# Layer-norm moments of both layers moved in between the next block's copies, with scratch output in p0 instead of s1

A Trainium2 kernel in raw Bass, reviewed for correctness before it was run.

## The reference

~~~python
import numpy as np
import jax
import jax.numpy as jnp
def _softmax(x, axis=-1):
    return jax.nn.softmax(x, axis=axis)
def _gelu(x):
    return jax.nn.gelu(x, approximate=True)
def _silu(x):
    return jax.nn.silu(x)
def _sigmoid(x):
    return jax.nn.sigmoid(x)
def _layernorm(x, axis=-1, eps=1e-05):
    m = jnp.mean(x, axis=axis, keepdims=True)
    v = jnp.var(x, axis=axis, keepdims=True)
    return (x - m) / jnp.sqrt(v + eps)
def _scatter_add(tgt, idx, src, axis=0):
    return tgt.at[idx].add(src)
def _segment_sum(src, seg, n):
    return jax.ops.segment_sum(src, seg, n)
kernel_name = 'mk_adj_resnorm_d2_adj_r2_33b544'
def setup_inputs(seed: int=0):
    np.random.seed(seed)
    _w = jnp.asarray
    def _rec_inputs():
        import jax
        import jax.numpy as jnp
        _gk = jax.random.key(seed)
        x = -0.000929 + 1 * jax.random.normal(jax.random.fold_in(_gk, 1), (8192, 128), jnp.float32)
        _a = jax.random.bernoulli(jax.random.fold_in(_gk, 2), 0.000244141, (8192, 8192))
        _a = jnp.logical_or(_a, jnp.swapaxes(_a, -1, -2))
        _a = jnp.logical_or(_a, jnp.eye(8192, dtype=bool))
        _af = _a.astype(jnp.float32)
        _af = _af * jax.random.uniform(jax.random.fold_in(_gk, 3), (8192, 8192), jnp.float32, 0.05, 1)
        adj = _af
        return (x, adj)
    x, adj = _rec_inputs()
    def _L0_gnn_setup():
        import jax, jax.numpy as jnp
        import numpy as np
        N = 4096
        IN_DIM = 128
        OUT_DIM = 128
        key = jax.random.key(seed)
        k1, k2, k3, k4 = jax.random.split(key, 4)
        X = jax.random.normal(k1, (N, IN_DIM), dtype=jnp.float32)
        A = jax.random.uniform(k2, (N, N), dtype=jnp.float32)
        limit = float(np.sqrt(6.0 / (IN_DIM + OUT_DIM)))
        W = jax.random.uniform(k3, (OUT_DIM, IN_DIM), dtype=jnp.float32, minval=-limit, maxval=limit)
        b = jnp.zeros((OUT_DIM,), dtype=jnp.float32)
        return {'X': X, 'A': A, 'W': W, 'b': b}
    _L0_gnn_all = _L0_gnn_setup()
    _L0_gnn_in = {k: v for k, v in _L0_gnn_all.items() if k in ('W', 'b')}
    del _L0_gnn_all
    def _L1_gnn_setup():
        import jax, jax.numpy as jnp
        import numpy as np
        N = 8192
        F_IN = 128
        F_OUT = 128
        K = 3
        key = jax.random.key(seed)
        k1, k2, k3 = jax.random.split(key, 3)
        x = jax.random.normal(k1, (N, F_IN), dtype=jnp.float32)
        L_tilde = jax.random.normal(k2, (N, N), dtype=jnp.float32) / jnp.sqrt(jnp.float32(N))
        weight = jax.random.normal(k3, (K, F_IN, F_OUT), dtype=jnp.float32) * (1.0 / np.sqrt(F_IN))
        bias = jnp.zeros((F_OUT,), dtype=jnp.float32)
        return {'x': x, 'L_tilde': L_tilde, 'weight': weight, 'bias': bias}
    _L1_gnn_all = _L1_gnn_setup()
    _L1_gnn_in = {k: v for k, v in _L1_gnn_all.items() if k in ('weight', 'bias')}
    del _L1_gnn_all
    return {'x': x, 'adj': adj, 'L0_gnn_W': _L0_gnn_in['W'], 'L0_gnn_b': _L0_gnn_in['b'], 'L1_gnn_weight': _L1_gnn_in['weight'], 'L1_gnn_bias': _L1_gnn_in['bias']}
def reference(x, adj, L0_gnn_W, L0_gnn_b, L1_gnn_weight, L1_gnn_bias):
    import jax
    import jax.numpy as jnp
    def _L0_gnn_ref(X, A, W, b):
        import jax, jax.numpy as jnp
        import numpy as np
        N = 4096
        IN_DIM = 128
        OUT_DIM = 128
        A_hat = A + jnp.eye(A.shape[0], dtype=A.dtype)
        degree = A_hat.sum(axis=1)
        d_inv_sqrt = degree ** (-0.5)
        d_inv_sqrt = jnp.where(jnp.isinf(d_inv_sqrt), 0.0, d_inv_sqrt)
        A_norm = d_inv_sqrt[:, None] * A_hat * d_inv_sqrt[None, :]
        h = A_norm @ X
        return h @ W.T + b
    def _L1_gnn_ref(x, L_tilde, weight, bias):
        import jax, jax.numpy as jnp
        import numpy as np
        N = 8192
        F_IN = 128
        F_OUT = 128
        K = 3
        T_prev = x
        T_curr = L_tilde @ x
        out = T_prev @ weight[0]
        if K > 1:
            out = out + T_curr @ weight[1]
        for k in range(2, K):
            T_next = 2.0 * (L_tilde @ T_curr) - T_prev
            out = out + T_next @ weight[k]
            T_prev, T_curr = (T_curr, T_next)
        return out + bias
    x = _layernorm(x + _L0_gnn_ref(x, adj, L0_gnn_W, L0_gnn_b), axis=-1)
    x = _layernorm(x + _L1_gnn_ref(x, adj, L1_gnn_weight, L1_gnn_bias), axis=-1)
    return x
_drawn_inputs = setup_inputs
def setup_inputs(seed=0):
    import zlib
    import numpy as np
    out = dict(_drawn_inputs(seed))
    spreads = {'L0_gnn_b': (0.0, 0.1), 'L1_gnn_bias': (0.0, 0.335)}
    factors = {}
    for name, (base, spread) in spreads.items():
        noise = np.random.default_rng([zlib.crc32(name.encode()), seed]).standard_normal(out[name].shape)
        drawn = base * np.exp(spread * noise) if base else spread * noise
        out[name] = jnp.asarray(drawn.astype(out[name].dtype))
    for name, factor in factors.items():
        out[name] = (out[name] * factor).astype(out[name].dtype)
    return out
~~~

## The kernel before

This version passed the check below.

Parts that the change does not touch are left out, as marked.

~~~python
from contextlib import ExitStack
import concourse.bass as bass
from concourse import mybir
ALU = mybir.AluOpType
ACT = mybir.ActivationFunctionType
AX_X = mybir.AxisListType.X
F32 = mybir.dt.float32
F32R = mybir.dt.float32r
BF16 = mybir.dt.bfloat16
P = 128
Q = 32
NQ = P // Q
BLK = 1024
HALF = 512
CH = BLK // P
COLS_Q = BLK // NQ
GR = HALF // Q
TILE = HALF * BLK // P
STRIPS = HALF // P
DMAS = 4
COLS_T = COLS_Q // 2
GC = 2
NG = CH // GC
GSZ = GC * HALF
LN_EPS = 1e-5
def tri(n):
    return n * (n + 1) // 2
def build(nc, x, adj, w0, b0, w1, b1, out):
    N, D = x.shape
    NB = N // BLK
    assert D == P and adj.shape[0] == N and NB >= 2 * STRIPS and NB % 2 == 0
    WITH = tri(NB)
    STRICT = tri(NB - 1)
    def q_1(i, j): return tri(i - 2) + (i - 1) + j
    def q_2(r, m): return STRICT + tri(r) + m
    def q_3(i, j): return STRICT + WITH + tri(i) + j
    def q_4(r, m): return STRICT + 2 * WITH + tri(r) + m
    def a_1(i, j): return q_1(i, j)
    def a_2(r, m): return STRICT + tri(r) + m
    def a_3(i, j): return STRICT + WITH + tri(i - 1) + j
    def a_4(r, m): return 2 * STRICT + WITH + tri(r) + m
    def b_2(r, m): return tri(r - 1) + m
    def b_3(i, j): return STRICT + tri(i) + j
    MID = NB // 2
    with ExitStack() as ctx:
        def sb(name, shape, dt=F32):
            return ctx.enter_context(nc.sbuf_tensor(name, shape, dt))
        def ps(name, shape):
            return ctx.enter_context(nc.psum_tensor(name, shape, F32))
        def sem(name):
            return ctx.enter_context(nc.semaphore(name))
# ... lines 52 to 146 left out
        DVE_CONST = 4 + NQ + NQ + 2
# ... lines 148 to 172 left out
        def _(sp):
# ... lines 174 to 177 left out
            def free(semaphore, count):
                if not isinstance(count, int) or count > 0:
                    alone(sp.wait_ge(semaphore, count))
            def tile(t, i, j, q):
                free(nat_free[t], q)
                for a in range(NQ):
                    src = adj[bass.ds(i * BLK, BLK), bass.ds(j * BLK + a * COLS_Q + t * COLS_T, COLS_T)]
                    dst = nat[t][Q * a:Q * a + Q, :].rearrange("r (g c) -> r g c", g=2 * GR)
                    sp.dma_start(dst, src.rearrange("(g r) c -> r g c", r=Q)).then_inc(tile_in[t], 16)
# ... lines 187 to 189 left out
            def strips(h, i, j, count):
                free(strips_free[h], count)
                for s in range(STRIPS):
                    src = adj[bass.ds(i * BLK + h * HALF + s * P, P), bass.ds(j * BLK, BLK)]
                    sp.dma_start(strip_of(h, s), src).then_inc(strips_in[h], 16)
            def row_1(i, more=None, strips_left=False):
                if more is None:
                    with sp.Fori(0, i) as m:
                        for t in range(2):
                            tile(t, i, m, q_1(i, m))
                            strips(t, i, NB - 1 - m, NB * i + m)
                    if strips_left:
                        with sp.Fori(0, NB - 2 * i) as e:
                            for h in range(2):
                                strips(h, i, i + e, NB * i + i + e)
                else:
                    with sp.Fori(0, more) as m:
                        square(i, m, q_1(i, m))
# ... lines 208 to 213 left out
            with sp.Fori(1, NB) as j:
                for h in range(2):
                    strips(h, 0, j, j)
            row_1(1, strips_left=True)
            with sp.Fori(2, MID) as i:
                row_1(i, strips_left=True)
            row_1(MID)
            with sp.Fori(0, NB - MID - 1) as k:
                row_1(MID + 1 + k, 2 * k + 2)
            with sp.Fori(0, NB) as r:
                with sp.Fori(0, r + 1) as m:
                    square(NB - 1 - r, NB - 1 - m, q_2(r, m))
            with sp.Fori(0, NB) as i:
                with sp.Fori(0, i + 1) as j:
                    square(i, j, q_3(i, j))
            with sp.Fori(0, NB) as r:
                with sp.Fori(0, r + 1) as m:
                    square(NB - 1 - r, NB - 1 - m, q_4(r, m))
        @block.gpsimd
        def _(pool):
            nc.gpsimd.memset(ident[:], 0.0).then_inc(pool_const, 1)
            nc.gpsimd.memset(neg_half[:], -0.5).then_inc(pool_const, 1)
            pool.wait_ge(pool_const, 2)
            nc.gpsimd.affine_select(out=ident[:], in_=ident[:], compare_op=ALU.not_equal, fill=1.0, base=0,
                                    pattern=[[-1, P]], channel_multiplier=1).then_inc(pool_const, 1)
            def load_x(i):
                for a in range(NQ):
                    dst = xrow[Q * a:Q * a + Q, :].rearrange("c (b d) -> c b d", b=CH)
                    pool.dma_start(dst, node_rows(x, i, a)).then_inc(xrow_in, 16)
            def power(dst, src, signal):
                nc.gpsimd.tensor_tensor(dst[:], src[:], neg_half[:], ALU.pow).then_inc(signal, 1)
            def low_group(q, h, g, first=False):
                pool.wait_ge(high_set, 2 * NG * q + NG * h + g + 1)
                if not (first and h == 0 and g < 2):
                    pool.wait_ge(used, 2 * NG * q + NG * h + g - 1)
                nc.gpsimd.tensor_tensor(low[g % 2][:], at[g][:], high[g][:].bitcast(F32), ALU.subtract).then_inc(low_pool, 1)
            def low_half(w_h, w_l, src, row, half, w_high, w_low, blocks):
                alone(pool.wait_ge(w_high, 2 * blocks + half + 1))
                part_ = slice(half * HALF, (half + 1) * HALF)
                nc.gpsimd.tensor_tensor(w_l[:, part_], halfof(src, row, half), w_h[:, part_].bitcast(F32),
                                        ALU.subtract).then_inc(w_low, 1)
            def low_block(q, row, a=None, b=None, first=False):
                for t in range(2):
                    if a is not None:
                        low_half(wa_h, wa_l, dx_t, row, t, wa_high, wa_low, a)
                    if b is not None:
                        low_half(wb_h, wb_l, x1, row, t, wb_high, wb_low, b)
                    low_group(q, t, 1, first)
                    low_group(q, t, 3)
            load_x(0)
            pool.wait_ge(safe_set, 1)
            power(root, safe, root_set)
            pool.wait_ge(dx_set, 1)
            load_x(1)
            low_block(0, 0, a=0, first=True)
            pool.wait_ge(safe_set, 2)
            power(root, safe, root_set)
            def row_1(i, more):
                alone(pool.wait_ge(dx_set, i))
                load_x(i)
                with pool.Fori(0, more if more is not None else i) as j:
                    low_block(q_1(i, j), j, a=a_1(i, j))
                if more is not None:
                    with pool.Fori(0, NB - i) as m:
                        low_block(q_1(i, more + m), i - 1 - m, a=a_1(i, more + m))
                pool.wait_ge(safe_set, i + 1)
                power(root, safe, root_set)
            with pool.Fori(2, MID + 1) as i:
                row_1(i, None)
            with pool.Fori(0, NB - MID - 1) as k:
                row_1(MID + 1 + k, 2 * k + 2)
            def power_norm(rows):
                pool.wait_ge(var_set, rows + 1)
                power(rstd, var, root_set)
                pool.wait_ge(root_set, NB + rows + 1)
                nc.gpsimd.tensor_tensor(shift[:], mean[:], rstd[:], ALU.mult).then_inc(rstd_set, 1)
            def bias_x(r):
                pool.wait_ge(xrow_in, 16 * NQ * (NB + r + 1))
                nc.gpsimd.tensor_tensor(per_chunk(xrow[:]), per_chunk(xrow[:]), over_chunks(bias0[:]),
                                        ALU.add).then_inc(xb_set, 1)
            pool.wait_ge(dx_set, NB)
            load_x(NB - 1)
            low_block(q_2(0, 0), NB - 1, a=a_2(0, 0))
            pool.wait_ge(const_in, 16 * 4)
            bias_x(0)
            power_norm(0)
            pool.wait_ge(z_set, 1)
            load_x(NB - 2)
            low_block(q_2(1, 0), NB - 1, a=a_2(1, 0), b=b_2(1, 0))
            low_block(q_2(1, 1), NB - 2, a=a_2(1, 1))
            bias_x(1)
            with pool.Fori(2, NB) as r:
                low_block(q_2(r, 0), NB - 1, a=a_2(r, 0), b=b_2(r, 0))
                power_norm(r - 1)
                alone(pool.wait_ge(z_set, r))
                load_x(NB - 1 - r)
                with pool.Fori(1, r) as m:
                    low_block(q_2(r, m), NB - 1 - m, a=a_2(r, m), b=b_2(r, m))
                low_block(q_2(r, r), NB - 1 - r, a=a_2(r, r))
                bias_x(r)
            power_norm(NB - 1)
            low_block(q_3(0, 0), 0, b=b_3(0, 0))
            low_block(q_3(1, 0), 0, a=a_3(1, 0), b=b_3(1, 0))
            low_block(q_3(1, 1), 1, b=b_3(1, 1))
            with pool.Fori(2, NB) as i:
                with pool.Fori(0, i) as j:
                    low_block(q_3(i, j), j, a=a_3(i, j), b=b_3(i, j))
                low_block(q_3(i, i), i, b=b_3(i, i))
            low_block(q_4(0, 0), NB - 1, a=a_4(0, 0))
            with pool.Fori(1, NB) as r:
                low_block(q_4(r, 0), NB - 1, a=a_4(r, 0))
                power_norm(NB + r - 1)
                with pool.Fori(1, r + 1) as m:
                    low_block(q_4(r, m), NB - 1 - m, a=a_4(r, m))
            power_norm(2 * NB - 1)
        @block.scalar
        def _(act):
            def copy(dst, src):
                return nc.scalar.activation(dst, src, ACT.Copy)
            def high_group(q, h, g, first=False):
                act.wait_ge(turned, 2 * NG * q + NG * h + g + 1)
                if h == 1 or not first:
                    act.wait_ge(used, 2 * NG * q + NG * (h - 1) + g + 1)
                copy(high[g][:], at[g][:]).then_inc(high_set, 1)
            def high_half(w_h, src, row, t, w_high, last):
                if last is not None:
                    act.wait_ge(used, 2 * NG * last + NG * (t + 1))
                part_ = slice(t * HALF, (t + 1) * HALF)
                copy(w_h[:, part_], halfof(src, row, t)).then_inc(w_high, 1)
            def high_block(q, row, a=None, b=None, first=False, between=None, beside=None):
                for t in range(2):
                    if a is not None:
                        high_half(wa_h, dx_t, row, t, wa_high, a if a is not False else None)
                    if b is not None:
                        high_half(wb_h, x1, row, t, wb_high, b if b is not False else None)
                    for g in range(NG):
                        high_group(q, t, g, first)
                        if beside is not None:
                            beside(t, g)
                        if (t, g) == (0, 1) and between is not None:
                            between(0)
                            between(1)
                    act.sem_inc(nat_free[t], 1)
            ups = up_sum[:].rearrange("p (s j) -> p s j", j=NB)
            def strip(h, s, j, count):
                if s == 0:
                    act.wait_ge(strips_in[h], 16 * DMAS * (count + 1))
                summed = nc.scalar.activation(strip_of(h, s), strip_of(h, s), ACT.Copy,
                                              accum_out=ups[:, STRIPS * h + s, bass.ds(j, 1)])
                if s == STRIPS - 1:
                    summed.then_inc(strips_free[h], 1)
            def strips(j, count):
                for h in range(2):
                    for s in range(STRIPS):
                        strip(h, s, j, count)
            def take_h(i, h):
                act.wait_ge(used, 2 * NG * q_1(i, i) - 1 + h)
                copy(halfof(part, i, h), acc_a[:, h]).then_inc(a_taken[h], 1)
            def row_1(i, more=None, strips_left=False):
                act.wait_ge(sums_set, i)
                copy(ups[:, :, bass.ds(i - 1, 1)], zero_s[:].unsqueeze(2)).then_inc(up_zeroed, 1)
                first = isinstance(i, int) and i == 1
                def block_1(place, j, beside=None):
                    q = q_1(i, place)
                    high_block(q, j, a=False if first else q - 1, first=first, beside=beside)
                def pair(m, place, j):
                    block_1(place, j, beside=lambda t, g: strip(t, g, NB - 1 - m, NB * i + m))
                if first:
                    act.wait_ge(dx_set, 1)
                    pair(0, 0, 0)
                elif more is None:
                    with act.Fori(0, i) as m:
                        act.wait_ge(dx_set, m + 1)
                        pair(m, m, m)
                else:
                    with act.Fori(0, more) as m:
                        block_1(m, m)
# ... lines 391 to 395 left out
                        strips(i + e, NB * i + i + e)
                with act.Fori(0, i):
                    for h in range(2):
                        act.sem_inc(strips_in[h], 16 * DMAS)
                        act.sem_inc(strips_free[h], 1)
                take_h(i, 0)
                take_h(i, 1)
            act.wait_ge(dve_const, DVE_CONST)
            with act.Fori(0, NB) as j:
                strips(j, j)
            row_1(1, strips_left=True)
            with act.Fori(2, MID) as i:
                row_1(i, strips_left=True)
            row_1(MID)
            with act.Fori(0, NB - MID - 1) as k:
                row_1(MID + 1 + k, 2 * k + 2)
            def features(t, b):
                return t[:, b * P:(b + 1) * P]
            def moments(rows):
                for b in range(CH):
                    summed = nc.scalar.activation(features(s1, b), features(z, b), ACT.Copy, accum_out=sums[:, b:b + 1])
                summed.then_inc(sum_set, 1)
                act.wait_ge(sum_set, rows + 1)
                nc.scalar.activation(mean[:], sums[:], ACT.Copy, scale=-1.0 / D).then_inc(mean_set, 1)
                act.wait_ge(mean_set, rows + 1)
                for b in range(CH):
                    summed = nc.scalar.activation(features(s1, b), features(z, b), ACT.Square, bias=mean[:, b:b + 1],
                                                  accum_out=squares[:, b:b + 1])
                summed.then_inc(square_set, 1)
                act.wait_ge(square_set, rows + 1)
                nc.scalar.activation(var[:], squares[:], ACT.Copy, scale=1.0 / D, bias=LN_EPS).then_inc(var_set, 1)
            def scale(rows, dst, signal):
                act.wait_ge(rstd_set, rows + 1)
                for b in range(CH):
                    scaled = nc.scalar.activation(dst(b), features(z, b), ACT.Identity, scale=rstd[:, b:b + 1],
                                                  bias=shift[:, b:b + 1])
                scaled.then_inc(signal, 1)
            def norm_0(r):
                act.wait_ge(z_set, r + 1)
                moments(r)
                scale(r, lambda b: x1[:, bass.ds((NB - 1 - r) * BLK + b * P, P)], x1_set)
            def take_b(r, h):
                act.wait_ge(p0_set, 2 * r + h + 1)
                copy(halfof(part, NB - 1 - r, h), acc_b[:, h]).then_inc(b_taken[h], 1)
            act.wait_ge(dx_set, NB)
            high_block(q_2(0, 0), NB - 1, a=q_2(0, 0) - 1)
            norm_0(0)
            act.wait_ge(x1_set, 1)
            high_block(q_2(1, 0), NB - 1, a=q_2(1, 0) - 1, b=False)
            high_block(q_2(1, 1), NB - 2, a=q_2(1, 1) - 1)
            with act.Fori(2, NB) as r:
                high_block(q_2(r, 0), NB - 1, a=q_2(r, 0) - 1, b=q_2(r, 0) - 2, between=lambda h: take_b(r - 1, h))
                norm_0(r - 1)
                with act.Fori(1, r) as m:
                    act.wait_ge(x1_set, m + 1)
                    high_block(q_2(r, m), NB - 1 - m, a=q_2(r, m) - 1, b=q_2(r, m) - 1)
                high_block(q_2(r, r), NB - 1 - r, a=q_2(r, r) - 1)
            take_b(NB - 1, 0)
            take_b(NB - 1, 1)
            norm_0(NB - 1)
            def take_t(i):
                act.wait_ge(t_ps, i + 1)
                copy(blockof(dx_t, i), s0[:]).then_inc(t_set, 1)
                act.wait_ge(t_set, i + 1)
            def take_u(i, h):
                act.wait_ge(p0_set, 2 * NB + 2 * i + h + 1)
                copy(halfof(part, i, h), acc_a[:, h]).then_inc(a_taken[h], 1)
            act.wait_ge(x1_set, NB)
            high_block(q_3(0, 0), 0, b=q_3(0, 0) - 2)
            take_t(0)
            high_block(q_3(1, 0), 0, a=q_3(1, 0) - 2, b=q_3(1, 0) - 1)
            high_block(q_3(1, 1), 1, b=q_3(1, 1) - 1)
            with act.Fori(2, NB) as i:
                high_block(q_3(i, 0), 0, a=q_3(i, 0) - 2, b=q_3(i, 0) - 1, between=lambda h: take_u(i - 1, h))
                take_t(i - 1)
                with act.Fori(1, i) as j:
                    high_block(q_3(i, j), j, a=q_3(i, j) - 1, b=q_3(i, j) - 1)
                high_block(q_3(i, i), i, b=q_3(i, i) - 1)
            take_u(NB - 1, 0)
            take_u(NB - 1, 1)
            take_t(NB - 1)
            def stage_rows(r):
                if not isinstance(r, int):
                    act.wait_ge(out_ps, r)
                copy(xrow[:], blockof(x1, NB - 1 - r)).then_inc(rows_set, 1)
                copy(trow[:], blockof(dx_t, NB - 1 - r)).then_inc(rows_set, 1)
            def take_rows(r):
                act.wait_ge(rows_ps, 2 * r + 1)
                copy(xrow[:], s0[:]).then_inc(p12_set, 1)
                act.wait_ge(rows_ps, 2 * r + 2)
                copy(trow[:], s1[:]).then_inc(p12_set, 1)
            def store(r):
                scale(NB + r, lambda b: features(z, b), y_set)
                act.wait_ge(y_set, r + 1)
                for a in range(NQ):
                    src = z[Q * a:Q * a + Q, :].rearrange("c (b d) -> c b d", b=CH)
                    act.dma_start(node_rows(out, NB - 1 - r, a), src).then_inc(y_out, 16)
            def moments_1(r):
                act.wait_ge(s0_read, NB + r + 1)
                moments(NB + r)
            act.wait_ge(z_set, NB)
            high_block(q_4(0, 0), NB - 1, a=q_4(0, 0) - 2)
            stage_rows(0)
            take_rows(0)
            with act.Fori(1, NB) as r:
                high_block(q_4(r, 0), NB - 1, a=q_4(r, 0) - 1)
                moments_1(r - 1)
                stage_rows(r)
                store(r - 1)
                with act.Fori(1, r + 1) as m:
                    high_block(q_4(r, m), NB - 1 - m, a=q_4(r, m) - 1)
                take_rows(r)
            moments_1(NB - 1)
            store(NB - 1)
            act.wait_ge(y_out, 16 * NQ * NB)
        @block.vector
        def _(dve):
            nc.vector.memset(zero_s[:], 0.0).then_inc(dve_const, 1)
            nc.vector.memset(zeros[:], 0.0).then_inc(dve_const, 1)
            nc.vector.memset(ones_r[:].bitcast(F32), 1.0).then_inc(dve_const, 1)
            nc.vector.memset(blockof(part, 0), 0.0).then_inc(dve_const, 1)
            for q in range(NQ):
                nc.vector.memset(same_q[q][:], 0.0).then_inc(dve_const, 1)
            dve.wait_ge(pool_const, 3)
            dve.wait_ge(dve_const, 4 + NQ)
            for q in range(NQ):
                rows = slice(Q * q, Q * q + Q)
                corner = ident[rows, Q * q:Q * q + Q].unsqueeze(1).broadcast_to([Q, NQ, Q])
                nc.vector.tensor_copy(same_q[q][rows, :].rearrange("p (a c) -> p a c", a=NQ), corner).then_inc(dve_const, 1)
            nc.vector.tensor_copy(ident_r[:], ident[:]).then_inc(dve_const, 1)
            dve.wait_ge(w0_turned, 1)
            nc.vector.tensor_copy(w0t[:], s1[:, 0:D]).then_inc(dve_const, 1)
            def own_order(signal, start):
                count = [0]
# ... lines 530 to 533 left out
                return step
            def turn(q, h, g, first=False):
                if h == 1 or not first:
                    if g % 2:
                        dve.wait_ge(low_pool, NG * q + NG // 2 * (h - 1) + g // 2 + 1)
                    else:
                        dve.wait_ge(low_dve, NG * q + NG // 2 * (h - 1) + g // 2 + 1)
                half, pair = g % 2, g // 2
                src = nat[h][:].rearrange("p (g b c) -> p g b c", g=2 * GR, b=CH // 2)
                src = src[:, GR * half:GR * (half + 1), GC * pair:GC * (pair + 1)]
                dst = at[g][:].rearrange("p (b g r) -> p g b r", b=GC, g=GR)
                nc.vector.transpose(dst, src).then_inc(turned, 1)
            def low_group(q, h, g, first=False):
                dve.wait_ge(high_set, 2 * NG * q + NG * h + g + 1)
                if not (first and h == 0 and g < 2):
                    dve.wait_ge(used, 2 * NG * q + NG * h + g - 1)
                nc.vector.tensor_tensor(low[g % 2][:], at[g][:], high[g][:].bitcast(F32), ALU.subtract).then_inc(low_dve, 1)
            def tile(q, h, first=False, between=None, late=None):
                dve.wait_ge(tile_in[h], 16 * DMAS * (q + 1))
                for g in range(0, NG, 2):
                    turn(q, h, g, first)
                    turn(q, h, g + 1, first)
                    if g == 0 and between is not None:
                        between(0)
                    if g > 0 and late is not None:
                        late()
                    low_group(q, h, g, first)
                    if g == 0 and between is not None:
                        between(1)
            def both(q, first=False, between=None, late=None):
                tile(q, 0, first, between)
                tile(q, 1, first, late=late)
            STEPS1 = NQ + 3
            def row_1(i):
                step = own_order(steps1, STEPS1 * i)
                lower = not isinstance(i, int) or i > 0
                if lower:
                    for h in range(2):
                        dve.wait_ge(used, 2 * NG * q_1(i, i) - 1 + h)
                        if not isinstance(i, int):
                            dve.wait_ge(deg_ps, i)
                        nc.vector.tensor_copy(packed(p0, h), in_order(acc_b[:, h])).then_inc(low_taken, 1)
                for h in range(2):
                    dve.wait_ge(strips_free[h], NB * i + NB)
# ... lines 578 to 581 left out
                for a in range(NQ):
                    rows = slice(Q * a, Q * a + Q)
                    step(nc.vector.tensor_scalar(deg[rows, :], s1[rows, CH * a:CH * a + CH], 1.0, None, ALU.add))
                if lower:
                    step(nc.vector.tensor_tensor(deg[:], deg[:], s1[:, 2 * GR:2 * GR + CH], ALU.add))
                else:
                    step(nc.vector.tensor_scalar(deg[:], deg[:], 0.0, None, ALU.add))
                step(nc.vector.tensor_scalar(is0[:], deg[:], 0.0, None, ALU.is_equal))
                nc.vector.tensor_tensor(safe[:], deg[:], is0[:], ALU.add).then_inc(safe_set, 1)
                dve.wait_ge(safe_set, i + 1)
                step(nc.vector.tensor_scalar(is0[:], is0[:], -1.0, 1.0, ALU.mult, ALU.add))
                dve.wait_ge(root_set, i + 1)
                d_i = dcol[:, bass.ds(i * CH, CH)]
                nc.vector.tensor_tensor(d_i, root[:], is0[:], ALU.mult).then_inc(d_set, 1)
                dve.wait_ge(d_set, i + 1)
                dve.wait_ge(xrow_in, 16 * NQ * (i + 1))
                nc.vector.tensor_tensor(per_chunk(blockof(dx_t, i)), per_chunk(xrow[:]), over_features(d_i),
                                        ALU.mult).then_inc(dx_set, 1)
            ups = up_sum[:].rearrange("p (s j) -> p s j", j=NB)
            row_1(0)
            both(0, first=True)
            row_1(1)
            with dve.Fori(2, NB) as i:
                with dve.Fori(0, i) as j:
                    both(q_1(i, j))
                row_1(i)
            def h_half(r, h):
                alone(dve.wait_ge(used, 2 * NG * q_2(r, r) + 2 * NG - 1 + h))
                nc.vector.tensor_tensor(packed(p0, h), in_order(acc_a[:, h]), in_order(halfof(part, NB - 1 - r, h)),
                                        ALU.add).then_inc(p0_set, 1)
            def z_0(r):
                i = NB - 1 - r
                dve.wait_ge(z_ps, r + 1)
                if not isinstance(r, int) or r > 0:
                    dve.wait_ge(x1_set, r)
                nc.vector.tensor_tensor(per_chunk(z[:]), per_chunk(s0[:]), over_features(dcol[:, bass.ds(i * CH, CH)]),
                                        ALU.mult).then_inc(s0_read, 1)
                dve.wait_ge(s0_read, r + 1)
                dve.wait_ge(xb_set, r + 1)
                nc.vector.tensor_tensor(z[:], z[:], xrow[:], ALU.add).then_inc(z_set, 1)
            for h in range(2):
                dve.wait_ge(a_taken[h], NB - 1)
            both(q_2(0, 0))
            h_half(0, 0)
            h_half(0, 1)
            dve.wait_ge(p0_set, 2)
            nc.vector.memset(blockof(part, NB - 1), 0.0).then_inc(part_zero, 1)
            z_0(0)
            both(q_2(1, 0))
            both(q_2(1, 1))
            with dve.Fori(2, NB) as r:
                both(q_2(r, 0), between=lambda h: h_half(r - 1, h), late=lambda: z_0(r - 1))
                with dve.Fori(1, r + 1) as m:
                    both(q_2(r, m))
            h_half(NB - 1, 0)
            h_half(NB - 1, 1)
            z_0(NB - 1)
            def t_half(i, h):
                if not isinstance(i, int) or i > 0:
                    dve.wait_ge(t_ps, i)
                alone(dve.wait_ge(used, 2 * NG * q_3(i, i) + 2 * NG - 1 + h))
                nc.vector.tensor_tensor(packed(p0, h), in_order(acc_b[:, h]), in_order(halfof(part, i, h)),
                                        ALU.add).then_inc(p0_set, 1)
            dve.wait_ge(part_zero, 1)
            for h in range(2):
                dve.wait_ge(b_taken[h], NB - 1)
            both(q_3(0, 0))
            t_half(0, 0)
            t_half(0, 1)
            dve.wait_ge(p0_set, 2 * NB + 2)
            nc.vector.memset(blockof(part, 0), 0.0).then_inc(part_zero, 1)
            both(q_3(1, 0))
            both(q_3(1, 1))
            with dve.Fori(2, NB) as i:
                both(q_3(i, 0), between=lambda h: t_half(i - 1, h))
                with dve.Fori(1, i + 1) as j:
                    both(q_3(i, j))
            t_half(NB - 1, 0)
            t_half(NB - 1, 1)
            def u_half(r, h):
                alone(dve.wait_ge(used, 2 * NG * q_4(r, r) + 2 * NG - 1 + h))
                nc.vector.tensor_tensor(packed(p0, h), in_order(acc_a[:, h]), in_order(halfof(part, NB - 1 - r, h)),
                                        ALU.add).then_inc(u_read, 1)
            def t2(r):
                dve.wait_ge(u_read, 2 * r + 2)
                dve.wait_ge(p12_set, 2 * r + 1)
                nc.vector.scalar_tensor_tensor(out=p0[:], in0=p0[:], scalar=2.0, in1=xrow[:], op0=ALU.mult,
                                               op1=ALU.subtract).then_inc(t2_set, 1)
            def z_1(r):
                dve.wait_ge(out_ps, r + 1)
                if isinstance(r, int) and r == 0:
                    dve.wait_ge(x1_set, NB)
                else:
                    dve.wait_ge(y_out, 16 * NQ * r)
                nc.vector.tensor_tensor(z[:], s0[:], blockof(x1, NB - 1 - r), ALU.add).then_inc(s0_read, 1)
            dve.wait_ge(t_ps, NB)
            dve.wait_ge(part_zero, 2)
            for h in range(2):
                dve.wait_ge(a_taken[h], 2 * NB - 2)
            both(q_4(0, 0))
            def row_4(r):
                tile(q_4(r, 0), 0, between=lambda h: u_half(r - 1, h))
                t2(r - 1)
                tile(q_4(r, 0), 1, late=lambda: z_1(r - 1))
                with dve.Fori(1, r + 1) as m:
                    both(q_4(r, m))
            row_4(1)
            with dve.Fori(2, NB) as r:
                row_4(r)
            u_half(NB - 1, 0)
            u_half(NB - 1, 1)
# ... lines 693 to 695 left out
        def _(pe):
            def chunk(t, b):
                return t[:, b * P:(b + 1) * P]
            def clear(acc, h):
                for b in range(HALF // P):
                    pe.matmul(acc[:, h, b * P:(b + 1) * P], zeros[:], zeros[:], start=(b == 0), stop=False,
                              skip_group_check=True)
            def add(to, w, m, stop=False):
                return pe.matmul(to, w, m, start=False, stop=stop, skip_group_check=True)
            def tile(q, t, a=None, b=None, sums=False, diagonal=False, opening=None):
                for g in range(NG):
                    h, pair = g % 2, g // 2
                    if g < 2 and opening is not None:
                        opening(h)
                    pe.wait_ge(high_set, 2 * NG * q + NG * t + g + 1)
                    products = [(acc_b, wb_h, wb_l, wb_low, b), (acc_a, wa_h, wa_l, wa_low, a)]
                    products = [p for p in products if p[-1] is not None]
                    for acc, w_h, w_l, w_low, blocks in products:
                        if g == 0:
                            pe.wait_ge(w_low, 2 * blocks + t + 1)
                        for c in range(GC):
# ... lines 717 to 724 left out
                            add(acc[:, h], chunk(w_l, ch), high[g][:, cols])
                    if sums:
                        for c in range(GC):
                            add(acc_b[:, h], ones_r[:], high[g][:, c * HALF:(c + 1) * HALF])
                    pe.wait_ge(low_pool if g % 2 else low_dve, NG * q + NG // 2 * t + g // 2 + 1)
                    for c in range(GC):
                        cols = slice(c * HALF, (c + 1) * HALF)
                        for acc, w_h, w_l, w_low, blocks in products:
                            last = add(acc[:, h], chunk(w_h, CH // 2 * t + GC * pair + c), low[g % 2][:, cols], stop=True)
                        if sums:
                            last = add(acc_b[:, h], ones_r[:], low[g % 2][:, cols], stop=True)
                    last.then_inc(used, 1)
            pe.wait_ge(const_in, 16 * 4)
            pe.wait_ge(pool_const, 3)
            pe.transpose(s1[:, 0:D], z[:, 0:D], ident[:]).then_inc(w0_turned, 1)
            pe.wait_ge(dve_const, DVE_CONST)
            def degrees(i):
# ... lines 742 to 769 left out
            def z_row(r):
                pe.wait_ge(p0_set, 2 * r + 2)
                if not isinstance(r, int) or r > 0:
                    pe.wait_ge(s0_read, r)
                for b in range(CH):
                    mm = pe.matmul(chunk(s0, b), chunk(p0, b), w0t[:], start=True, stop=True, skip_group_check=True)
# ... lines 776 to 805 left out
            def t_row(i):
                pe.wait_ge(p0_set, 2 * NB + 2 * i + 2)
                if isinstance(i, int) and i == 0:
                    pe.wait_ge(s0_read, NB)
                else:
                    pe.wait_ge(t_set, i)
# ... lines 812 to 842 left out
            def rows_back(r):
                pe.wait_ge(s0_read, NB + r)
                pe.wait_ge(rows_set, 2 * r + 2)
                for b in range(CH):
# ... lines 847 to 879 left out
_INPUTS = ["x", "adj", "L0_gnn_W", "L0_gnn_b", "L1_gnn_weight", "L1_gnn_bias"]
def kernel(**inputs):
# ... lines 882 to 886 left out
    for name in _INPUTS:
        a = np.ascontiguousarray(inputs[name])
        arrays[f"in_{name}"] = a
        args.append(nc.dram_tensor(f"in_{name}", a.shape, mybir.dt.from_np(a.dtype), kind="ExternalInput").ap())
    out = nc.dram_tensor("out_rows", arrays["in_x"].shape, F32, kind="ExternalOutput").ap()
# ... lines 892 to 894 left out
~~~

## The change

The row statistics of each layer norm used to run as one lump on the scalar engine between two adjacency blocks. The change cuts them into four pieces and issues one piece after each `high_group` of the first half of block 1 in the following row, so that the vector, tensor and Pool engines stay fed. The discarded elementwise results go to `p0` in place of the PSUM tensor `s1`, and new `var_set` waits on the vector engine protect `p0`. The Pool engine runs `power_norm` late inside the same block, and the first trip of each row loop is peeled off where it needs a different form.

~~~diff
--- before.py
+++ after.py
@@ -251,15 +251,17 @@
                 alone(pool.wait_ge(w_high, 2 * blocks + half + 1))
                 part_ = slice(half * HALF, (half + 1) * HALF)
                 nc.gpsimd.tensor_tensor(w_l[:, part_], halfof(src, row, half), w_h[:, part_].bitcast(F32),
                                         ALU.subtract).then_inc(w_low, 1)
-            def low_block(q, row, a=None, b=None, first=False):
+            def low_block(q, row, a=None, b=None, first=False, late=None):
                 for t in range(2):
                     if a is not None:
                         low_half(wa_h, wa_l, dx_t, row, t, wa_high, wa_low, a)
                     if b is not None:
                         low_half(wb_h, wb_l, x1, row, t, wb_high, wb_low, b)
                     low_group(q, t, 1, first)
+                    if t == 1 and late is not None:
+                        late()
                     low_group(q, t, 3)
             load_x(0)
             pool.wait_ge(safe_set, 1)
             power(root, safe, root_set)
@@ -301,17 +303,25 @@
             load_x(NB - 2)
             low_block(q_2(1, 0), NB - 1, a=a_2(1, 0), b=b_2(1, 0))
             low_block(q_2(1, 1), NB - 2, a=a_2(1, 1))
             bias_x(1)
-            with pool.Fori(2, NB) as r:
+            def row_2(r, longer):
                 low_block(q_2(r, 0), NB - 1, a=a_2(r, 0), b=b_2(r, 0))
-                power_norm(r - 1)
+                if not longer:
+                    power_norm(r - 1)
                 alone(pool.wait_ge(z_set, r))
                 load_x(NB - 1 - r)
-                with pool.Fori(1, r) as m:
-                    low_block(q_2(r, m), NB - 1 - m, a=a_2(r, m), b=b_2(r, m))
+                if longer:
+                    low_block(q_2(r, 1), NB - 2, a=a_2(r, 1), b=b_2(r, 1), late=lambda: power_norm(r - 1))
+                    with pool.Fori(2, r) as m:
+                        low_block(q_2(r, m), NB - 1 - m, a=a_2(r, m), b=b_2(r, m))
+                else:
+                    low_block(q_2(r, 1), NB - 2, a=a_2(r, 1), b=b_2(r, 1))
                 low_block(q_2(r, r), NB - 1 - r, a=a_2(r, r))
                 bias_x(r)
+            row_2(2, False)
+            with pool.Fori(3, NB) as r:
+                row_2(r, True)
             power_norm(NB - 1)
             low_block(q_3(0, 0), 0, b=b_3(0, 0))
             low_block(q_3(1, 0), 0, a=a_3(1, 0), b=b_3(1, 0))
             low_block(q_3(1, 1), 1, b=b_3(1, 1))
@@ -319,13 +329,17 @@
                 with pool.Fori(0, i) as j:
                     low_block(q_3(i, j), j, a=a_3(i, j), b=b_3(i, j))
                 low_block(q_3(i, i), i, b=b_3(i, i))
             low_block(q_4(0, 0), NB - 1, a=a_4(0, 0))
-            with pool.Fori(1, NB) as r:
+            def row_4(r, longer):
                 low_block(q_4(r, 0), NB - 1, a=a_4(r, 0))
-                power_norm(NB + r - 1)
-                with pool.Fori(1, r + 1) as m:
-                    low_block(q_4(r, m), NB - 1 - m, a=a_4(r, m))
+                low_block(q_4(r, 1), NB - 2, a=a_4(r, 1), late=lambda: power_norm(NB + r - 1))
+                if longer:
+                    with pool.Fori(2, r + 1) as m:
+                        low_block(q_4(r, m), NB - 1 - m, a=a_4(r, m))
+            row_4(1, False)
+            with pool.Fori(2, NB) as r:
+                row_4(r, True)
             power_norm(2 * NB - 1)
         @block.scalar
         def _(act):
             def copy(dst, src):
@@ -410,31 +424,41 @@
             with act.Fori(0, NB - MID - 1) as k:
                 row_1(MID + 1 + k, 2 * k + 2)
             def features(t, b):
                 return t[:, b * P:(b + 1) * P]
-            def moments(rows):
-                for b in range(CH):
-                    summed = nc.scalar.activation(features(s1, b), features(z, b), ACT.Copy, accum_out=sums[:, b:b + 1])
-                summed.then_inc(sum_set, 1)
-                act.wait_ge(sum_set, rows + 1)
-                nc.scalar.activation(mean[:], sums[:], ACT.Copy, scale=-1.0 / D).then_inc(mean_set, 1)
-                act.wait_ge(mean_set, rows + 1)
-                for b in range(CH):
-                    summed = nc.scalar.activation(features(s1, b), features(z, b), ACT.Square, bias=mean[:, b:b + 1],
-                                                  accum_out=squares[:, b:b + 1])
-                summed.then_inc(square_set, 1)
-                act.wait_ge(square_set, rows + 1)
-                nc.scalar.activation(var[:], squares[:], ACT.Copy, scale=1.0 / D, bias=LN_EPS).then_inc(var_set, 1)
+            def moments(rows, ready, k):
+                half = range(CH // 2) if k % 2 == 0 else range(CH // 2, CH)
+                if k == 0:
+                    act.wait_ge(*ready)
+                for b in half:
+                    if k < 2:
+                        summed = nc.scalar.activation(features(p0, b), features(z, b), ACT.Copy, accum_out=sums[:, b:b + 1])
+                    else:
+                        summed = nc.scalar.activation(features(p0, b), features(z, b), ACT.Square,
+                                                      bias=mean[:, b:b + 1], accum_out=squares[:, b:b + 1])
+                if k == 1:
+                    summed.then_inc(sum_set, 1)
+                    act.wait_ge(sum_set, rows + 1)
+                    nc.scalar.activation(mean[:], sums[:], ACT.Copy, scale=-1.0 / D).then_inc(mean_set, 1)
+                    act.wait_ge(mean_set, rows + 1)
+                if k == 3:
+                    summed.then_inc(square_set, 1)
+                    act.wait_ge(square_set, rows + 1)
+                    nc.scalar.activation(var[:], squares[:], ACT.Copy, scale=1.0 / D, bias=LN_EPS).then_inc(var_set, 1)
             def scale(rows, dst, signal):
                 act.wait_ge(rstd_set, rows + 1)
                 for b in range(CH):
                     scaled = nc.scalar.activation(dst(b), features(z, b), ACT.Identity, scale=rstd[:, b:b + 1],
                                                   bias=shift[:, b:b + 1])
                 scaled.then_inc(signal, 1)
+            def moments_0(r, k):
+                moments(r, (z_set, r + 1), k)
+            def x1_row(r):
+                scale(r, lambda b: x1[:, bass.ds((NB - 1 - r) * BLK + b * P, P)], x1_set)
             def norm_0(r):
-                act.wait_ge(z_set, r + 1)
-                moments(r)
-                scale(r, lambda b: x1[:, bass.ds((NB - 1 - r) * BLK + b * P, P)], x1_set)
+                for k in range(4):
+                    moments_0(r, k)
+                x1_row(r)
             def take_b(r, h):
                 act.wait_ge(p0_set, 2 * r + h + 1)
                 copy(halfof(part, NB - 1 - r, h), acc_b[:, h]).then_inc(b_taken[h], 1)
             act.wait_ge(dx_set, NB)
@@ -442,14 +466,24 @@
             norm_0(0)
             act.wait_ge(x1_set, 1)
             high_block(q_2(1, 0), NB - 1, a=q_2(1, 0) - 1, b=False)
             high_block(q_2(1, 1), NB - 2, a=q_2(1, 1) - 1)
-            with act.Fori(2, NB) as r:
+            def block_2(r, m, beside=None):
+                high_block(q_2(r, m), NB - 1 - m, a=q_2(r, m) - 1, b=q_2(r, m) - 1, beside=beside)
+            def block_20(r):
                 high_block(q_2(r, 0), NB - 1, a=q_2(r, 0) - 1, b=q_2(r, 0) - 2, between=lambda h: take_b(r - 1, h))
-                norm_0(r - 1)
-                with act.Fori(1, r) as m:
+            block_20(2)
+            norm_0(1)
+            act.wait_ge(x1_set, 2)
+            block_2(2, 1)
+            high_block(q_2(2, 2), NB - 3, a=q_2(2, 2) - 1)
+            with act.Fori(3, NB) as r:
+                block_20(r)
+                block_2(r, 1, beside=lambda t, g: moments_0(r - 1, g) if t == 0 else None)
+                x1_row(r - 1)
+                with act.Fori(2, r) as m:
                     act.wait_ge(x1_set, m + 1)
-                    high_block(q_2(r, m), NB - 1 - m, a=q_2(r, m) - 1, b=q_2(r, m) - 1)
+                    block_2(r, m)
                 high_block(q_2(r, r), NB - 1 - r, a=q_2(r, r) - 1)
             take_b(NB - 1, 0)
             take_b(NB - 1, 1)
             norm_0(NB - 1)
@@ -489,24 +523,29 @@
                 act.wait_ge(y_set, r + 1)
                 for a in range(NQ):
                     src = z[Q * a:Q * a + Q, :].rearrange("c (b d) -> c b d", b=CH)
                     act.dma_start(node_rows(out, NB - 1 - r, a), src).then_inc(y_out, 16)
-            def moments_1(r):
-                act.wait_ge(s0_read, NB + r + 1)
-                moments(NB + r)
+            def moments_1(r, k):
+                moments(NB + r, (s0_read, NB + r + 1), k)
             act.wait_ge(z_set, NB)
             high_block(q_4(0, 0), NB - 1, a=q_4(0, 0) - 2)
             stage_rows(0)
             take_rows(0)
-            with act.Fori(1, NB) as r:
+            def row_4(r, longer):
                 high_block(q_4(r, 0), NB - 1, a=q_4(r, 0) - 1)
-                moments_1(r - 1)
                 stage_rows(r)
+                high_block(q_4(r, 1), NB - 2, a=q_4(r, 1) - 1,
+                           beside=lambda t, g: moments_1(r - 1, g) if t == 0 else None)
                 store(r - 1)
-                with act.Fori(1, r + 1) as m:
-                    high_block(q_4(r, m), NB - 1 - m, a=q_4(r, m) - 1)
+                if longer:
+                    with act.Fori(2, r + 1) as m:
+                        high_block(q_4(r, m), NB - 1 - m, a=q_4(r, m) - 1)
                 take_rows(r)
-            moments_1(NB - 1)
+            row_4(1, False)
+            with act.Fori(2, NB) as r:
+                row_4(r, True)
+            for k in range(4):
+                moments_1(NB - 1, k)
             store(NB - 1)
             act.wait_ge(y_out, 16 * NQ * NB)
         @block.vector
         def _(dve):
@@ -605,8 +644,10 @@
                 with dve.Fori(0, i) as j:
                     both(q_1(i, j))
                 row_1(i)
             def h_half(r, h):
+                if h == 0 and (not isinstance(r, int) or r > 0):
+                    dve.wait_ge(var_set, r)
                 alone(dve.wait_ge(used, 2 * NG * q_2(r, r) + 2 * NG - 1 + h))
                 nc.vector.tensor_tensor(packed(p0, h), in_order(acc_a[:, h]), in_order(halfof(part, NB - 1 - r, h)),
                                         ALU.add).then_inc(p0_set, 1)
             def z_0(r):
@@ -638,8 +679,10 @@
             z_0(NB - 1)
             def t_half(i, h):
                 if not isinstance(i, int) or i > 0:
                     dve.wait_ge(t_ps, i)
+                if isinstance(i, int) and i == 0 and h == 0:
+                    dve.wait_ge(var_set, NB)
                 alone(dve.wait_ge(used, 2 * NG * q_3(i, i) + 2 * NG - 1 + h))
                 nc.vector.tensor_tensor(packed(p0, h), in_order(acc_b[:, h]), in_order(halfof(part, i, h)),
                                         ALU.add).then_inc(p0_set, 1)
             dve.wait_ge(part_zero, 1)
@@ -658,8 +701,10 @@
                     both(q_3(i, j))
             t_half(NB - 1, 0)
             t_half(NB - 1, 1)
             def u_half(r, h):
+                if h == 0 and (not isinstance(r, int) or r > 0):
+                    dve.wait_ge(var_set, NB + r)
                 alone(dve.wait_ge(used, 2 * NG * q_4(r, r) + 2 * NG - 1 + h))
                 nc.vector.tensor_tensor(packed(p0, h), in_order(acc_a[:, h]), in_order(halfof(part, NB - 1 - r, h)),
                                         ALU.add).then_inc(u_read, 1)
             def t2(r):
~~~

## The check

The check is the build for the chip, then a run in the instruction-level simulator with its race detector on. The run must end, and the outputs must be finite and agree with the reference within bounds. The ways it can end:

A. it passes
B. a data race: two accesses to the same memory (SBUF, PSUM or DRAM) that nothing orders, a PSUM bank conflict among them
C. a semaphore race: a wait that different increments can meet, or an increment or clear that is not ordered with a wait and can change what the wait sees
D. deadlock or hang: instructions wait on each other for ever, whether the build finds the cycle, the simulator stops, or the run times out
E. NaN or inf turns up in an output or on the way
F. wrong values: finite, but they differ from the reference by more than the check allows
G. a read of memory that was never written or still holds another tile's data, or an access out of bounds
H. the build refuses the kernel: no space, an operand or instruction that the hardware rules do not allow, or a check of the builder such as low-precision accumulation
I. the chip stops the program with an error

## The review, before the run

Numbers used: NB = 8, NG = 4, NQ = 4.

**p0 as scratch, layer 0.** PE reads `p0` in `z_row(r)`. DVE's `z_0(r)` waits `z_ps >= r+1` before it raises `z_set`, and the scalar engine starts `moments_0(r, 0)` only after `z_set >= r+1`. The next writer, `h_half(r+1, 0)`, waits `var_set >= r+1`, which `moments(r)` raises last. Safe, and `h == 1` follows on the same engine.

**p0, layer 1.** `t_half(0, 0)` waits `var_set >= NB`, and the `t_half` calls of later rows wait `t_ps`. `u_half(r, 0)` waits `var_set >= NB + r`, the end of `moments_1(r-1)`. `moments_1` begins after `s0_read >= NB+r+1`, behind `out_ps`. Safe.

**mean, var, sums, rstd, shift.** `x1_row(r-1)` or `store(r-1)` waits `rstd_set` before the next row's moments start. Pool has then finished with `mean` and `var`. `scale` precedes the next `var_set`, so `rstd` and `shift` are not overwritten early. Safe.

**Progress.** All four pieces run in t = 0 of block 1. Pool's `late` comes in t = 1, after `low_group(q, 1, 1)`. `x1_row` and `store` wait only after the block's last `high_group`. `z_0(r-1)` runs in DVE's block 0 and needs nothing from block 1. No cycle found.

**Peeled trips in phase 2.** Row 2 has m = 1 and the diagonal on both engines. `Fori(2, r)` from r = 3 continues at m = 2. `x1_set >= 2` is waited before `block_2(2, 1)` and still holds in later rows. Pool's block order matches. Counts agree.

**Phase 4, row 1 on the scalar engine.** This deserves the least trust. The old loop `with act.Fori(1, NB) as r:` passed a loop register to `stage_rows`. The new code calls `row_4(1, False)`, so `stage_rows(1)` receives a Python integer. The unchanged helper reads:

`if not isinstance(r, int): act.wait_ge(out_ps, r)`

The test was written for `stage_rows(0)`, the only integer call before. Now `out_ps >= 1` is not waited for at r = 1. The old order also had a second guard, because `moments_1(0)` stood before `stage_rows(1)` and waited `s0_read >= NB+1`, which follows `out_ps >= 1`. That wait now comes after `stage_rows`.

So `copy(xrow[:], blockof(x1, NB-2))` and the `trow` copy have only the waits of `high_block(q_4(1, 0))` behind them. With q = q_4(1, 0):
- The last `used` wait is `2*NG*q + NG*0 + 3 + 1`, the end of PE's t = 0 half.
- The last `turned` wait is the transpose of t = 1, g = 3. DVE issues it after `t2(0)` but before `late()`, that is before `z_1(0)` waits `out_ps`.

`take_rows(0)` put the turned T0 and T1 rows in `xrow` and `trow` for PE's row-0 output product. That product also needs `p0` from `t2(0)`, which DVE issues after t = 0 of this block. The PE body is partly left out. The natural place for the product is between t = 0 and t = 1, since DVE withholds `low_group(q, 1, 2)` until `out_ps`. None of the scalar engine's waits covers PE work that late.

DVE's own read of `xrow` in `t2(0)` is covered through `turned`. PE's reads of `xrow` and `trow` are not. The scalar engine may overwrite both with row-1 data while PE still multiplies row 0. From r = 2 the register form restores the wait.

A happens-before detector should report this whatever the timing. If it did not, output block NB-1 could come out wrong.

**Operands and numerics.** The arithmetic is unchanged. `p0` takes the same [128, 128] slices as `s1` did, and dropping the `s1` writes removes PSUM traffic.

Chances: A 7%, B 84%, C 2%, D 3%, E 0.5%, F 2%, G 0.5%, H 0.5%, I 0.5%.

Forecast: B

## The result

The version failed with a data race.

~~~text
RaceCondition: Single-core race (core 0)
WRITE(xrow) without proper synchronization with prior op READ(xrow) which is PE instruction #9315, but this WRITE is only synchronized with PE instructions through #9313.
Prior Instruction I-8290 :  PE Matmult out=[dt.float32@s0_set:[[1024, 128], [1, 128]]] in=[dt.float32@cheb_set:[[384, 128], [1, 128]], dt.float32@xrow_set:[[1024, 128], [1, 128]]] start_tensor_calc=False stop_tensor_calc=False tile_size=(128, 128) tile_position=(0, 0) 
Current Instruction I-4411 : ACT Activation out=[dt.float32@xrow_set:[[1024, 128], [1, 1024]]] in=[dt.float32@x1_set+6144:[[8192, 128], [1, 1024]], 0, 1, 0] func=ActivationFunctionType.Copy  update:S[rows_set]++1
~~~

## The repair

A later version passed the same check. Against the failing version:

~~~diff
--- before.py
+++ after.py
@@ -503,19 +503,19 @@
                 high_block(q_3(i, 0), 0, a=q_3(i, 0) - 2, b=q_3(i, 0) - 1, between=lambda h: take_u(i - 1, h))
                 take_t(i - 1)
                 with act.Fori(1, i) as j:
                     high_block(q_3(i, j), j, a=q_3(i, j) - 1, b=q_3(i, j) - 1)
                 high_block(q_3(i, i), i, b=q_3(i, i) - 1)
             take_u(NB - 1, 0)
             take_u(NB - 1, 1)
             take_t(NB - 1)
             def stage_rows(r):
-                if not isinstance(r, int):
+                if not isinstance(r, int) or r > 0:
                     act.wait_ge(out_ps, r)
                 copy(xrow[:], blockof(x1, NB - 1 - r)).then_inc(rows_set, 1)
                 copy(trow[:], blockof(dx_t, NB - 1 - r)).then_inc(rows_set, 1)
             def take_rows(r):
                 act.wait_ge(rows_ps, 2 * r + 1)
                 copy(xrow[:], s0[:]).then_inc(p12_set, 1)
                 act.wait_ge(rows_ps, 2 * r + 2)
                 copy(trow[:], s1[:]).then_inc(p12_set, 1)
             def store(r):
~~~

## Why

The fault is a wait that vanishes in the peeled trip of the last phase on the scalar engine. The helper `stage_rows`, which the change leaves alone, reads:

`if not isinstance(r, int):`
`act.wait_ge(out_ps, r)`

Before the change it was called with the integer 0 in `stage_rows(0)`, where no earlier product exists, and otherwise with the register of `with act.Fori(1, NB) as r:`. The integer test therefore stood in for "r is 0". The change peels the first trip as `row_4(1, False)`. Inside it, `stage_rows(r)` gets the integer 1, and no wait on `out_ps` is emitted.

The same edit removed the other cover. `moments_1(r - 1)` used to stand before `stage_rows(r)` and waited `s0_read >= NB + r`. For r = 1, `z_1(0)` on the vector engine raises that value, after `dve.wait_ge(out_ps, r + 1)`. The moments now run in `beside` of the next block, after `stage_rows`. Either guard alone would have kept the order.

The tool's message fits r = 1. The write is the scalar copy into `xrow` from `x1_set+6144`. With NB = 8, 6144 is 6 × 1024, so the source is block 6 = NB - 1 - r, and r = 1. The read is a matmul into `s0` with a `cheb` weight and `xrow`, in the middle of an accumulation. It is the row-0 product, on the data that `take_rows(0)` put into `xrow`.

What still orders the scalar engine behind PE are the waits of `high_block(q_4(1, 0))`. Here q = 28 + 72 + 1 = 101. The last direct wait is `used >= 8*101 + 4 = 812`, the end of PE's t = 0 half. The last `turned` wait, 816, is the transpose of t = 1, g = 3. The vector engine issues that transpose before `late()` reaches the `out_ps` wait of `z_1(0)`. The tool finds the copy ordered through PE #9313 and the read at #9315, just past that point. That #9313 is the matmul that raises `used` to 812 is a fitting inference, because the PE lines for this row are left out.

The repair changes one condition, to `if not isinstance(r, int) or r > 0:`. The call with 1 now emits `act.wait_ge(out_ps, 1)`, while the call with 0 still emits none. This is a cure. `z_1` trusts the same semaphore before it reads `s0`, and the passing run shows that it also orders the reads of `xrow`. The `trow` copy follows the wait on the same engine, so it is covered as well.

The scratch move to `p0`, the new `var_set` waits, Pool's `late` and the peeling in phase 2 are unchanged in the later version that passed. They have no part in this fault.

The evidence does not settle whether `trow` would also have been reported, since the message names only one conflict. It also does not show whether the simulated timing would have given wrong values.

## On a chip

It could do harm: the scalar engine may overwrite `xrow` with row-1 data while PE still reads it for the row-0 product, which would spoil output block NB - 1. The Trainium skill's page "Trainium Architecture — The Big Picture" states that engines run in parallel, are ordered only by semaphores, and that unsynchronised access to the same memory is a real hazard. Whether the copy would arrive early enough on a chip is not run.

## The review in hindsight

The forecast and the place were right. The deciding step was to ask what type the argument has in the peeled call: "The new code calls `row_4(1, False)`, so `stage_rows(1)` receives a Python integer." The review then checked whether anything else supplied the lost order. It found that the moved `moments_1` had been the second guard, and that the remaining `used` and `turned` waits stop at the end of PE's t = 0 half.

The position of the row-0 product in the PE stream was inferred from the vector engine's order, because the PE lines are left out, and the review said so. The tool's numbers, synchronised through #9313 with the read at #9315, agree with that inference. The review expected the unordered reads to cover both `xrow` and `trow`. The run confirms only `xrow`, the one the message names.

## What to carry to other kernels

When a trip is peeled off a hardware loop, the loop variable turns from a register into a Python integer. Read every helper called in that trip for tests such as `isinstance(r, int)`, and check what they emit for the new integer value. When work is moved later on an engine, list the waits it carried, and check whether the instructions now ahead of it relied on them to reuse a buffer.
